# A change to a kernel

A Trainium2 kernel in raw Bass. Each change is traced through the code before it is run; then its result is given, and at the end why.

## The inputs

From the reference program:

~~~python
kernel_name = 'mk_lm_tower_d1_tok_ids1024_r4_0a50e3'
~~~

The reference program's inputs, by name, type and shape:

~~~text
x: int32 [4, 512]
L0_tok_e: float32 [8000, 256]
L0_attn_Wq: float32 [256, 256]
L0_attn_Wk: float32 [256, 256]
L0_attn_Wv: float32 [256, 256]
L0_ffn_W_r: float32 [256, 256]
L0_ffn_W_k: float32 [256, 256]
L0_ffn_W_v: float32 [256, 256]
L0_ffn_mu_r: float32 [256]
L0_ffn_mu_k: float32 [256]
~~~

## The kernel

This version passes the check below.

~~~python
import concourse.bass as bass
from concourse import mybir
from contextlib import ExitStack
F32 = mybir.dt.float32
BF16 = mybir.dt.bfloat16
I32 = mybir.dt.int32
ALU = mybir.AluOpType
ACT = mybir.ActivationFunctionType
AX = mybir.AxisListType
B, T, C = 4, 512, 256
H, D = 16, 16
P = 128
NT = T // P
NC = C // P
GH = 4
NG = H // GH
NH = H // NC
VW = 32
LEAD = 6
SCALE = 1.0 / float(C) ** 0.5
EPS = 1e-5
Q_SLOTS = (0, 0, 0, 1, 1, 2)
K_SLOTS = (0, 1, 2, 0, 1, 0)
NS = len(Q_SLOTS)
KS = NS * D
NM = 3
WQ, WK, WV, WR, WF, WO = range(6)
TASKS = {
    (0, 0): ("fr", 1, -2), (0, 1): ("oT", 2, -1), (1, 0): ("fv", 0, -2), (1, 1): ("xT", 0, 1), (2, 0): ("fv", 1, -2),
    (2, 1): ("mT", 1, 0), (3, 0): ("xT", 1, 1), (3, 1): ("qk", 0, 1), (4, 0): ("qk", 1, 1), (4, 1): ("oT", 3, -1),
    (5, 1): ("qk", 2, 1), (6, 0): ("qk", 3, 1), (6, 1): ("mT", 2, 0), (8, 0): ("v", 0, 1), (8, 1): ("oT", 0, 0),
    (9, 1): ("v", 1, 1), (10, 1): ("mT", 3, 0), (11, 0): ("yT", 0, -1), (11, 1): ("yT", 1, -1), (12, 1): ("oT", 1, 0),
    (13, 1): ("fk", 0, -1), (14, 0): ("fk", 1, -1), (14, 1): ("mT", 0, 1), (15, 0): ("fr", 0, -1),
}
WEIGHT_TASKS = {(11, 0): ("w", WR, 0), (12, 0): ("w", WF, 0), (13, 0): ("w", WO, 0)}
LATER = {(1, 0): (9, 0), (2, 0): (9, 1)}
PER_BATCH = {"oT": NG, "mT": NG, "xT": NC, "qk": 2 * NC, "v": NT // 2, "yT": NC, "fk": NC, "fr": NT // 2,
             "fv": NT // 2}
def build(nc, ids, e, wq, wk, wv, wr, wf, wo, mu, out):
    ctx = ExitStack()
    with ctx:
        def sb(name, shape, dt=F32):
            return ctx.enter_context(nc.sbuf_tensor(name, shape, dt))
        def pb(name, shape, dt=F32):
            return ctx.enter_context(nc.psum_tensor(name, shape, dt))
        def sem(name):
            return ctx.enter_context(nc.semaphore(name))
        q_stack = sb("q_stack", [P, H, T], BF16)
        k_stack = sb("k_stack", [P, H, T], BF16)
        probs = sb("probs", [P, 2 * GH, NT, T])
        v_aug = sb("v_aug", [P, NT, H, VW])
        v_new = sb("v_new", [P, NT, H, D])
        h_all = sb("h_all", [P, B * NT, C])
        xn = sb("xn", [P, NT, C])
        xnT = sb("xnT", [P, NC, T])
        qk_part = sb("qk_part", [P, 2 * NC, 3, T], BF16)
        rest = sb("rest", [P, 2, T])
        pvT = sb("pvT", [P, T])
        attn = sb("attn", [P, NT, C])
        h2 = sb("h2", [P, 2, NT, C])
        yn = sb("yn", [P, NT, C])
        ynT = sb("ynT", [P, NC, T + 1])
        dT = rest
        xrT = sb("xrT", [P, NC, T])
        xkT = sb("xkT", [P, NC, T])
        kaT = sb("kaT", [P, NC, T])
        tanh = sb("tanh", [P, NT, C])
        y = sb("y", [P, NT, C])
        wT = sb("wT", [P, 6, NC, C])
        w_nat = probs[:, 0:1, :, :].rearrange("p a b t -> p (a b t)")[:, 0:3 * NC * C].rearrange(
            "p (m r c) -> p m r c", m=3, r=NC)
        w_nat_mix = {WR: y[:, 0:NC, :], WF: y[:, NC:NT, :], WO: tanh[:, 0:NC, :]}
        ones = sb("ones", [NM, T], BF16)
        mu_c = sb("mu_c", [P, 2, NC])
        id_i = sb("id_i", [P, B * NT], I32)
        id_c = sb("id_c", [P, B * NT], I32)
        id_f = sb("id_f", [P, B * NT])
        id_g = sb("id_g", [P, B * NT])
        known = sb("known", [P, B * NT])
        ident = sb("ident", [P, P])
        ident_b = sb("ident_b", [P, P], BF16)
        stats = sb("stats", [P, 2, NT, 6])
        mean_var = sb("mean_var", [P, 2, NT, 2])
        rstd = sb("rstd", [P, 2, NT])
        half = sb("half", [P, NT])
        neg_max = sb("neg_max", [P, 2, GH, NT])
        m_rest = sb("m_rest", [P, 2, GH * NT])
        m_part = sb("m_part", [P, NM, GH * NT], BF16)
        mT = sb("mT", [NM * GH * NT, P], BF16)
        rden = sb("rden", [P, NT, GH])
        ps_st = [pb(f"ps_st{i}", [P, 2, T]) for i in range(2)]
        ps_mx = [pb(f"ps_mx{i}", [P, T]) for i in range(2)]
        ps_pv = pb("ps_pv", [P, T])
        ps_bg = pb("ps_bg", [P, T])
        w_loaded, ids_loaded, mu_loaded = sem("w_loaded"), sem("ids_loaded"), sem("mu_loaded")
        w_mix_loaded, ones_ready, ones_filled = sem("w_mix_loaded"), sem("ones_ready"), sem("ones_filled")
        gathered = [sem(f"gathered{i}") for i in range(B)]
        ids_ready, ident_zero, ident_ready = sem("ids_ready"), sem("ident_zero"), sem("ident_ready")
        id_step, consts_ready, masked = sem("id_step"), sem("consts_ready"), sem("masked")
        w_psum, w_ready = sem("w_psum"), sem("w_ready")
        st_ready, exp_done = sem("st_ready"), sem("exp_done")
        mx_ready, mx_reduced = sem("mx_ready"), sem("mx_reduced")
        pv_done, pvT_ready = sem("pv_done"), sem("pvT_ready")
        filled = [sem(f"filled{c}") for c in range(NC)]
        m_filled = [sem(f"m_filled{i}") for i in range(2)]
        m_step, m_split = sem("m_step"), sem("m_split")
        v_copied = sem("v_copied")
        part1_ready, rest_ready, part2_ready, rest2_ready, part3_ready = (
            sem("part1_ready"), sem("rest_ready"), sem("part2_ready"), sem("rest2_ready"), sem("part3_ready"))
        ln_stats = [sem("ln1_stats"), sem("ln2_stats")]
        ln_var = [sem("ln1_var"), sem("ln2_var")]
        ln_veps = [sem("ln1_veps"), sem("ln2_veps")]
        ln_rstd = [sem("ln1_rstd"), sem("ln2_rstd")]
        ln_done = [sem("ln1_done"), sem("ln2_done")]
        rden_ready, h2_ready = sem("rden_ready"), sem("h2_ready")
        d_ready, mixed, squared = sem("d_ready"), sem("mixed"), sem("squared")
        y_ready, out_done = sem("y_ready"), sem("out_done")
        start_done = sem("start_done")
        full = {k: sem(f"{k}_full") for k in PER_BATCH}
        taken = {k: sem(f"{k}_taken") for k in PER_BATCH}
        def wait(eng, s, value):
            if not isinstance(value, int) or value > 0:
                eng.wait_ge(s, value)
        def nth(kind, i, b):
            return PER_BATCH[kind] * b + (i + 1)
        def tasks_of(b):
            tasks = {at: (kind, i, b + who) for at, (kind, i, who) in TASKS.items() if 0 <= b + who < B}
            if b == 0:
                tasks |= WEIGHT_TASKS
            if b >= B:
                tasks = {LATER.get(at, at): t for at, t in tasks.items()}
            return dict(sorted(tasks.items()))
        spare = [ps_bg, *(ps_st[i][:, k, :] for i in range(2) for k in range(2))]
        bank_of, occupant_before, latest = {}, {}, {m + 1: ("w", m, 0) for m in (WQ, WK, WV)}
        for b in range(-1, B + 2):
            for n, task in enumerate(tasks_of(b).values()):
                k = 0 if 0 <= b < B else n % len(spare)
                bank_of[task] = spare[k][:, :]
                occupant_before[task] = latest.get(k)
                latest[k] = task
        block = ctx.enter_context(nc.Block())
        def weight_out(copy, m, bank):
            for c in range(NC):
                src = bank[:, c * C:(c + 1) * C]
                dst = wT[:, m, c, :]
                if m in (WQ, WK):
                    src = src.rearrange("p (c h d) -> p c h d", c=NC, h=NH)
                    dst = dst.rearrange("p (c d h) -> p c h d", c=NC, h=NH)
                last = copy(dst, src)
            return last
        @block.sync
        def _(sp):
            nc.sync.dma_start(id_i[:], ids).then_inc(ids_loaded, 16)
            for m, w in ((WQ, wq), (WK, wk), (WV, wv)):
                nc.sync.dma_start(w_nat[:, m, :, :], w.rearrange("(r p) c -> p r c", p=P)).then_inc(w_loaded, 16)
            for m, w in ((WR, wr), (WF, wf), (WO, wo)):
                nc.sync.dma_start(w_nat_mix[m], w.rearrange("(r p) c -> p r c", p=P)
                                  ).then_inc(w_mix_loaded, 16)
            nc.sync.dma_start(mu_c[:], mu).then_inc(mu_loaded, 16)
            sp.wait_ge(ones_ready, 1)
            nc.sync.dma_start(k_stack[KS:KS + NM, :, :], ones[:, :].unsqueeze(1).broadcast_to([NM, H, T])
                              ).then_inc(ones_filled, 16)
            def fill(c, b):
                wait(sp, part3_ready, 2 * NC * b + 2 * c + 2)
                wait(sp, st_ready, 2 * H * (b - 1) + 2 * NH * (c + 1))
                for s in range(NS):
                    for stack, slots, qk in ((q_stack, Q_SLOTS, 0), (k_stack, K_SLOTS, 1)):
                        nc.sync.dma_start(stack[s * D:(s + 1) * D, c * NH:(c + 1) * NH, :],
                                          qk_part[:, 2 * c + qk, slots[s], :]).then_inc(filled[c], 16)
            def fill_max(g, b):
                wait(sp, taken["mT"], nth("mT", g, b))
                wait(sp, st_ready, 2 * H * b + (8 * g + 8 - 2 * H))
                nc.sync.dma_start(q_stack[KS:KS + NM, g * GH:(g + 1) * GH, :], mT[:, :]).then_inc(m_filled[g % 2], 16)
            def iteration(b):
                nxt, cur, prv, prv2 = (0 <= b + who < B for who in (1, 0, -1, -2))
                for j in range(H):
                    if j == 0 and cur:
                        fill(1, b)
                    if j == 3 and cur:
                        fill_max(1, b)
                    if j == 7:
                        if cur:
                            fill_max(2, b)
                    if j == 8 and nxt:
                        fill(0, b + 1)
                    if j == 11 and cur:
                        fill_max(3, b)
                    if j == (3 if cur else 10) and prv2:
                        for i in range(2):
                            wait(sp, y_ready, 2 * (b - 2) + i + 1)
                            rows = out[:, (b - 2) * NT + 2 * i:(b - 2) * NT + 2 * i + 2, :]
                            nc.sync.dma_start(rows, y[:, 2 * i:2 * i + 2, :]).then_inc(out_done, 16)
                    if j == 15 and nxt:
                        fill_max(0, b + 1)
            for b in range(-1, B + 2):
                iteration(b)
            sp.wait_ge(out_done, 2 * 16 * B)
        @block.gpsimd
        def _(pool):
            nc.gpsimd.memset(ident[:], 0.0).then_inc(ident_zero, 1)
            nc.gpsimd.memset(ident_b[:], 0.0).then_inc(ident_zero, 1)
            pool.wait_ge(ident_zero, 2)
            for m in (ident, ident_b):
                nc.gpsimd.affine_select(out=m[:], in_=m[:], compare_op=ALU.not_equal, fill=1.0, base=0,
                                        pattern=[[-1, P]], channel_multiplier=1).then_inc(ident_ready, 1)
            pool.wait_ge(ids_ready, 1)
            def gather(b):
                for t in range(b * NT, (b + 1) * NT):
                    nc.gpsimd.indirect_dma_start(h_all[:, t, :], None, e,
                                                 bass.IndirectOffsetOnAxis(ap=id_c[:, t:t + 1], axis=0)
                                                 ).then_inc(gathered[b], 16)
            gather(0)
            nc.gpsimd.memset(half[:], -0.5).then_inc(consts_ready, 1)
            nc.gpsimd.memset(ynT[:, :, 0:1], 0.0).then_inc(consts_ready, 1)
            pool.wait_ge(consts_ready, 2)
            def rstd_of(ln, b):
                wait(pool, ln_stats[ln], b + 1)
                nc.gpsimd.tensor_scalar(rstd[:, ln, :], mean_var[:, ln, :, 1], EPS, None, ALU.add
                                        ).then_inc(ln_veps[ln], 1)
                wait(pool, ln_veps[ln], b + 1)
                nc.gpsimd.tensor_tensor(rstd[:, ln, :], rstd[:, ln, :], half[:], ALU.pow).then_inc(ln_rstd[ln], 1)
            def split_max(g, b):
                gi = NG * b + g
                wait(pool, mx_reduced, 16 * b + 16 * b * 3 + (16 * g + 16))
                nm = neg_max[:, g % 2, :, :].rearrange("p h t -> p (h t)")
                wait(pool, full["mT"], gi)
                nc.gpsimd.tensor_copy(m_part[:, 0, :], nm).then_inc(m_step, 1)
                wait(pool, m_step, 4 * gi + 1)
                nc.gpsimd.tensor_tensor(m_rest[:, 0, :], nm, m_part[:, 0, :], ALU.subtract).then_inc(m_step, 1)
                wait(pool, m_step, 4 * gi + 2)
                nc.gpsimd.tensor_copy(m_part[:, 1, :], m_rest[:, 0, :]).then_inc(m_step, 1)
                wait(pool, m_step, 4 * gi + 3)
                nc.gpsimd.tensor_tensor(m_rest[:, 1, :], m_rest[:, 0, :], m_part[:, 1, :], ALU.subtract).then_inc(m_step, 1)
                wait(pool, m_step, 4 * gi + 4)
                nc.gpsimd.tensor_copy(m_part[:, 2, :], m_rest[:, 1, :]).then_inc(m_split, 1)
            def third_part(i, b):
                wait(pool, part2_ready, 2 * NC * b + (i + 1))
                nc.gpsimd.tensor_tensor(qk_part[:, i, 2, :], rest[:, i % 2, :], qk_part[:, i, 1, :], ALU.subtract
                                        ).then_inc(part3_ready, 1)
            def iteration(b):
                nxt, cur, prv, prv2 = (0 <= b + who < B for who in (1, 0, -1, -2))
                for j in range(H):
                    if j == 13 and b + 2 < B:
                        rstd_of(0, b + 2)
                    if j == 1 and nxt and not cur:
                        rstd_of(0, b + 1)
                        if not cur:
                            nc.gpsimd.memset(v_aug[:], 1.0).then_inc(consts_ready, 1)
                            pool.wait_ge(consts_ready, 3)
                            gather(1)
                    if j == 3 and cur and b + 2 < B:
                        gather(b + 2)
                    if j in (2, 6, 10) and cur:
                        split_max((j + 2) // 4, b)
                    if j == 14 and nxt:
                        split_max(0, b + 1)
                    if 1 <= j <= NT and cur:
                        kt = j - 1
                        wait(pool, taken["v"], nth("v", kt // 2, b))
                        wait(pool, pv_done, 4 * NG * b + (kt - 3))
                        nc.gpsimd.tensor_copy(v_aug[:, kt, :, 0:D], v_new[:, kt, :, :]).then_inc(v_copied, 1)
                    if j in (5, 7) and nxt:
                        for i in (j - 5, j - 4):
                            third_part(i, b + 1)
                    if j == 6 and prv and cur:
                        wait(pool, taken["oT"], nth("oT", 3, b - 1))
                        wait(pool, y_ready, 2 * (b - 2))
                        nc.gpsimd.tensor_tensor(h2[:, (b - 1) % 2], h_all[:, (b - 1) * NT:b * NT, :], attn[:], ALU.add
                                                ).then_inc(h2_ready, 1)
                    if j == 9 and prv:
                        rstd_of(1, b - 1)
                    if j == 12 and prv and cur:
                        for c in range(NC):
                            wait(pool, taken["yT"], nth("yT", c, b - 1))
                            wait(pool, mixed, 2 * NC * (b - 1))
                            nc.gpsimd.tensor_tensor(dT[:, c, :], ynT[:, c, 1:T + 1], ynT[:, c, 0:T], ALU.subtract
                                                    ).then_inc(d_ready, 1)
                    if j == 15 and prv and cur:
                        for c in range(NC):
                            wait(pool, taken["fk"], nth("fk", c, b - 1))
                            nc.gpsimd.tensor_tensor(kaT[:, c, :], kaT[:, c, :], kaT[:, c, :], ALU.mult
                                                    ).then_inc(squared, 1)
            for b in range(-1, B + 2):
                iteration(b)
        @block.scalar
        def _(act):
            for m in (WQ, WK, WV):
                act.wait_ge(w_psum, m + 1)
                weight_out(nc.scalar.copy, m, spare[m + 1]).then_inc(w_ready, 1)
            def exponentials(b, j, p):
                n = 2 * (H * b + j) + p
                wait(act, st_ready, n + 1)
                if p == 0 and j % GH == 0:
                    wait(act, pv_done, 4 * NG * b + (j - 4))
                nc.scalar.activation(probs[:, j % (2 * GH), 2 * p:2 * p + 2, :], ps_st[p][:, :, :], ACT.Exp,
                                     scale=SCALE).then_inc(exp_done, 1)
            def second_part(i, b):
                wait(act, rest_ready, 2 * NC * b + (i + 1))
                nc.scalar.copy(qk_part[:, i, 1, :], rest[:, i % 2, :]).then_inc(part2_ready, 1)
            def background(task):
                kind, i, b = task
                if kind in ("oT", "fv"):
                    return
                if kind == "w":
                    act.wait_ge(w_psum, i + 1)
                    weight_out(nc.scalar.copy, i, ps_bg).then_inc(w_ready, 1)
                    return
                bank = bank_of[task]
                wait(act, full[kind], nth(kind, i, b))
                if kind == "xT":
                    wait(act, full["v"], 2 * b)
                    nc.scalar.copy(xnT[:, i, :], bank).then_inc(taken[kind], 1)
                if kind == "qk":
                    wait(act, filled[i // 2], 16 * 2 * NS * b)
                    nc.scalar.copy(qk_part[:, i, 0, :], bank).then_inc(part1_ready, 1)
                if kind == "v":
                    wait(act, v_copied, NT * b)
                    nc.scalar.copy(v_new[:, 2 * i:2 * i + 2, :, :].rearrange("p t h d -> p (t h d)"), bank
                                   ).then_inc(taken[kind], 1)
                if kind == "mT":
                    g = NG * b + i
                    wait(act, m_filled[(i + 1) % 2], 16 * (2 * b + (i + 1) // 2))
                    nc.scalar.copy(mT[:], bank[0:NM * GH * NT, 0:P // 2].bitcast(BF16)).then_inc(taken[kind], 1)
                if kind == "yT":
                    wait(act, mixed, 2 * NC * b)
                    nc.scalar.copy(ynT[:, i, 1:T + 1], bank).then_inc(taken[kind], 1)
                if kind == "fk":
                    wait(act, full["fv"], 2 * b)
                    nc.scalar.activation(kaT[:, i, :], bank, ACT.Relu).then_inc(taken[kind], 1)
                if kind == "fr":
                    wait(act, taken["fv"], 2 * b)
                    nc.scalar.activation(tanh[:, 2 * i:2 * i + 2, :].rearrange("p t c -> p (t c)"), bank,
                                         ACT.Tanh, scale=0.5).then_inc(taken[kind], 1)
            def iteration(b):
                nxt, cur, prv, prv2 = (0 <= b + who < B for who in (1, 0, -1, -2))
                tasks = tasks_of(b)
                for j in range(H):
                    done = j // GH - 2 if j % GH == 0 else None
                    if done is not None and (cur if done >= 0 else prv):
                        wait(act, pv_done, 4 * NG * b + (4 * done + 4))
                        wait(act, full["oT"], NG * b + done)
                        nc.scalar.copy(pvT[:], ps_pv[:]).then_inc(pvT_ready, 1)
                    for p in range(2):
                        if cur:
                            exponentials(b, j, p)
                        if (j, p) in tasks:
                            kind, i, whose = tasks[j, p]
                            background(tasks[j, p])
                            if kind == "qk" and not cur:
                                second_part(i, whose)
                        at = (j, 0) if p else (j - 1, 1)
                        if cur and at in tasks and tasks[at][0] == "qk":
                            second_part(*tasks[at][1:])
            for b in range(-1, B + 2):
                iteration(b)
        @block.vector
        def _(dve):
            vocab = e.shape[0]
            dve.wait_ge(ids_loaded, 16)
            nc.vector.tensor_copy(id_f[:], id_i[:]).then_inc(id_step, 1)
            dve.wait_ge(id_step, 1)
            nc.vector.tensor_scalar(id_g[:], id_f[:], 0.0, float(vocab - 1), ALU.max, ALU.min).then_inc(id_step, 1)
            dve.wait_ge(id_step, 2)
            nc.vector.tensor_copy(id_c[:], id_g[:]).then_inc(ids_ready, 1)
            nc.vector.tensor_tensor(known[:], id_f[:], id_g[:], ALU.is_equal).then_inc(id_step, 1)
            dve.wait_ge(id_step, 3)
            nc.vector.memset(ones[:], 1.0).then_inc(ones_ready, 1)
            def mask(b, t):
                dve.wait_ge(gathered[b], 16 * NT)
                n = b * NT + t
                nc.vector.tensor_scalar(h_all[:, n, :], h_all[:, n, :], known[:, n:n + 1], None, ALU.mult
                                        ).then_inc(masked, 1)
                dve.wait_ge(masked, n + 1)
            def ln_statistics(ln, b, t):
                src = h_all[:, b * NT + t, :] if ln == 0 else h2[:, b % 2, t, :]
                nc.vector.bn_stats(stats[:, ln, t, :], src).then_inc(ln_var[ln], 1)
            def ln_aggregate(ln, b):
                wait(dve, ln_var[ln], NT * (b + 1))
                for t in range(NT):
                    last = nc.vector.bn_aggr(mean_var[:, ln, t, :], stats[:, ln, t, :])
                last.then_inc(ln_stats[ln], 1)
            def ln_apply(ln, b, tiles):
                wait(dve, ln_rstd[ln], b + 1)
                wait(dve, full["xT" if ln == 0 else "yT"], NC * b)
                for t in tiles:
                    src = h_all[:, b * NT + t, :] if ln == 0 else h2[:, b % 2, t, :]
                    nc.vector.tensor_scalar((xn, yn)[ln][:, t, :], src, mean_var[:, ln, t, 0:1],
                                            rstd[:, ln, t:t + 1], ALU.subtract, ALU.mult).then_inc(ln_done[ln], 1)
            def maxima(b, head, g, tiles):
                for t in tiles:
                    n = 4 * H * b + (4 * head + t)
                    wait(dve, mx_ready, n + 1)
                    if head % GH == 0 and t == 0:
                        wait(dve, m_split, NG * b + (g - 1))
                    nc.vector.tensor_reduce(neg_max[:, g % 2, head % GH, t:t + 1], ps_mx[t % 2][:], AX.X, ALU.max,
                                            negate=True).then_inc(mx_reduced, 1)
            def background(task, cur):
                kind, i, b = task
                bank = bank_of[task]
                if kind == "qk":
                    n = 2 * NC * b + i
                    wait(dve, part1_ready, n + 1)
                    wait(dve, part3_ready, n - 1)
                    nc.vector.tensor_tensor(rest[:, i % 2, :], bank, qk_part[:, i, 0, :], ALU.subtract
                                            ).then_inc(rest_ready, 1)
                if kind == "oT":
                    wait(dve, full["oT"], nth("oT", i, b))
                    sums = bank.rearrange("p (t h w) -> p t h w", t=NT, h=GH)
                    wait(dve, taken["oT"], NG * b + i)
                    nc.vector.reciprocal(rden[:], sums[:, :, :, D]).then_inc(rden_ready, 1)
                    wait(dve, rden_ready, NG * b + (i + 1))
                    if i == 0:
                        wait(dve, h2_ready, b)
                    dst = attn[:, :, i * GH * D:(i + 1) * GH * D].rearrange("p t (h d) -> p t h d", h=GH)
                    nc.vector.tensor_tensor(dst, sums[:, :, :, 0:D], rden[:, :, :].unsqueeze(3).broadcast_to([P, NT, GH, D]),
                                            ALU.mult).then_inc(taken["oT"], 1)
                if kind == "fv":
                    wait(dve, full["fv"], nth("fv", i, b))
                    wait(dve, taken["fr"], nth("fr", i, b))
                    wait(dve, out_done, 16 * 2 * b)
                    flat = lambda a: a[:, 2 * i:2 * i + 2, :].rearrange("p t c -> p (t c)")
                    nc.vector.scalar_tensor_tensor(flat(y), flat(tanh), 1.0, bank, ALU.add, ALU.mult
                                                   ).then_inc(taken["fv"], 1)
                    wait(dve, taken["fv"], nth("fv", i, b))
                    nc.vector.scalar_tensor_tensor(flat(y), flat(y), 0.5, flat(h2[:, b % 2]), ALU.mult, ALU.add
                                                   ).then_inc(y_ready, 1)
                if kind == "fk" and not cur:
                    wait(dve, taken["fk"], nth("fk", i, b))
                    nc.vector.tensor_tensor(kaT[:, i, :], kaT[:, i, :], kaT[:, i, :], ALU.mult).then_inc(squared, 1)
            def mix(m, dst, b):
                wait(dve, full["fr"], 2 * b)
                for c in range(NC):
                    wait(dve, d_ready, NC * b + (c + 1))
                    nc.vector.scalar_tensor_tensor(dst[:, c, :], dT[:, c, :], mu_c[:, m, c:c + 1],
                                                   ynT[:, c, 0:T], ALU.mult, ALU.add).then_inc(mixed, 1)
            def iteration(b):
                nxt, cur, prv, prv2 = (0 <= b + who < B for who in (1, 0, -1, -2))
                tasks = tasks_of(b)
                for j in range(H):
                    head, ahead = (j + LEAD) % H, (j + LEAD) // H
                    todo = [0, 1, 2, 3] if (nxt if ahead else cur) else []
                    if b < 0 and j == 0:
                        for t in range(NT):
                            mask(0, t)
                            ln_statistics(0, 0, t)
                        ln_aggregate(0, 0)
                    if j in (9, 11) and b + 2 < B:
                        for t in (j - 9, j - 8):
                            mask(b + 2, t)
                            ln_statistics(0, b + 2, t)
                    if j == 11 and b + 2 < B:
                        ln_aggregate(0, b + 2)
                    if j < 2 and nxt:
                        ln_apply(0, b + 1, (2 * j, 2 * j + 1))
                    if j == 7 and prv:
                        if not cur:
                            wait(dve, taken["oT"], nth("oT", 3, b - 1))
                            wait(dve, y_ready, 2 * (b - 2))
                            nc.vector.tensor_tensor(h2[:, (b - 1) % 2], h_all[:, (b - 1) * NT:b * NT, :], attn[:], ALU.add
                                                    ).then_inc(h2_ready, 1)
                        wait(dve, h2_ready, b)
                    if j in (7, 8) and prv:
                        for t in (2 * (j - 7), 2 * (j - 7) + 1):
                            ln_statistics(1, b - 1, t)
                    if j == 8 and prv:
                        ln_aggregate(1, b - 1)
                    for p in range(2):
                        if todo:
                            maxima(b + ahead, head, head // GH, todo[2 * p:2 * p + 1])
                        if (j, p) in tasks:
                            background(tasks[j, p], cur)
                        if j == 10 and prv:
                            ln_apply(1, b - 1, (2 * p, 2 * p + 1))
                        if todo:
                            maxima(b + ahead, head, head // GH, todo[2 * p + 1:2 * p + 2])
                    if j == 12 and prv:
                        if not cur:
                            for c in range(NC):
                                wait(dve, taken["yT"], nth("yT", c, b - 1))
                                nc.vector.tensor_tensor(dT[:, c, :], ynT[:, c, 1:T + 1], ynT[:, c, 0:T], ALU.subtract
                                                        ).then_inc(d_ready, 1)
                        wait(dve, mu_loaded, 16)
                        mix(1, xkT, b - 1)
                    if j == (13 if cur else 12) and prv:
                        mix(0, xrT, b - 1)
            for b in range(-1, B + 2):
                iteration(b)
        @block.tensor
        def _(pe):
            def transpose_weight(m, src, bank):
                for c in range(NC):
                    for r in range(NC):
                        last = nc.tensor.transpose(bank[:, c * C + r * P:c * C + (r + 1) * P],
                                                   src[:, r, c * P:(c + 1) * P], ident[:])
                last.then_inc(w_psum, 1)
            pe.wait_ge(ident_ready, 2)
            for m in (WQ, WK, WV):
                pe.wait_ge(w_loaded, 3 * 16)
                transpose_weight(m, w_nat[:, m], spare[m + 1])
            def scores_transposed(b, j, p):
                n = 2 * (H * b + j) + p
                if p == 0 and j % GH == 0:
                    g = j // GH
                    wait(pe, m_filled[g % 2], 16 * (2 * b + (g // 2 + 1)))
                wait(pe, exp_done, n - 1)
                for i in range(2):
                    kt = 2 * p + i
                    last = nc.tensor.matmul(ps_st[p][:, i, :], k_stack[0:KS + NM, j, kt * P:(kt + 1) * P],
                                            q_stack[0:KS + NM, j, :], start=True, stop=True)
                last.then_inc(st_ready, 1)
            def scores_for_max(b, head, tiles):
                if head % NH == 0 and tiles[0] == 0:
                    wait(pe, filled[head // NH], 16 * 2 * NS * (b + 1))
                for t in tiles:
                    n = 4 * H * b + (4 * head + t)
                    wait(pe, mx_reduced, n - 1)
                    nc.tensor.matmul(ps_mx[t % 2][:], q_stack[0:KS, head, t * P:(t + 1) * P], k_stack[0:KS, head, :],
                                     start=True, stop=True).then_inc(mx_ready, 1)
            def weighted_sums(b, g, kt):
                gi = NG * b + g
                if kt == 0:
                    wait(pe, exp_done, 8 * gi + 8)
                    wait(pe, pvT_ready, gi)
                wait(pe, v_copied, NT * b + (kt + 1))
                for h in range(GH):
                    last = nc.tensor.matmul(ps_pv[h * VW:(h + 1) * VW, :], v_aug[:, kt, g * GH + h, :],
                                            probs[:, (g % 2) * GH + h, kt, :], start=(kt == 0), stop=(kt == NT - 1),
                                            tile_position=(0, h * VW))
                last.then_inc(pv_done, 1)
            def background(task):
                kind, i, b = task
                bank = bank_of[task]
                mm, last = nc.tensor.matmul, None
                if kind == "w":
                    wait(pe, w_mix_loaded, 3 * 16)
                    transpose_weight(i, w_nat_mix[i], bank)
                    return
                if kind in ("xT", "yT"):
                    ln = 0 if kind == "xT" else 1
                    wait(pe, ln_done[ln], NT * (b + 1))
                    for t in range(NT):
                        last = nc.tensor.transpose(bank[:, t * P:(t + 1) * P], (xn, yn)[ln][:, t, i * P:(i + 1) * P],
                                                   ident[:])
                if kind == "qk":
                    wait(pe, taken["xT"], NC * (b + 1))
                    wait(pe, w_ready, WV + 1)
                    tile, m = i // 2, (WQ, WK)[i % 2]
                    for c in range(NC):
                        last = mm(bank[:], wT[:, m, c, tile * P:(tile + 1) * P], xnT[:, c, :],
                                  start=(c == 0), stop=(c == NC - 1))
                if kind == "v":
                    for t in range(2):
                        for c in range(NC):
                            tok = 2 * i + t
                            last = mm(bank[:, t * C:(t + 1) * C], xnT[:, c, tok * P:(tok + 1) * P], wT[:, WV, c, :],
                                      start=(c == 0), stop=(c == NC - 1))
                if kind == "mT":
                    wait(pe, m_split, NG * b + (i + 1))
                    last = nc.tensor.transpose(bank[0:NM * GH * NT, 0:P // 2].bitcast(BF16),
                                               m_part[:, :, :].rearrange("p a n -> p (a n)"), ident_b[:])
                if kind == "oT":
                    wait(pe, pvT_ready, NG * b + (i + 1))
                    for t in range(NT):
                        last = nc.tensor.transpose(bank[:, t * P:(t + 1) * P], pvT[:, t * P:(t + 1) * P], ident[:])
                if kind == "fk":
                    wait(pe, mixed, 2 * NC * b + NC)
                    wait(pe, w_ready, 6)
                    for c in range(NC):
                        last = mm(bank[:], wT[:, WF, c, i * P:(i + 1) * P], xkT[:, c, :],
                                  start=(c == 0), stop=(c == NC - 1))
                if kind == "fr":
                    wait(pe, mixed, 2 * NC * (b + 1))
                    for t in range(2):
                        for c in range(NC):
                            tok = 2 * i + t
                            last = mm(bank[:, t * C:(t + 1) * C], xrT[:, c, tok * P:(tok + 1) * P], wT[:, WR, c, :],
                                      start=(c == 0), stop=(c == NC - 1))
                if kind == "fv":
                    wait(pe, squared, NC * (b + 1))
                    for t in range(2):
                        for c in range(NC):
                            tok = 2 * i + t
                            last = mm(bank[:, t * C:(t + 1) * C], kaT[:, c, tok * P:(tok + 1) * P], wT[:, WO, c, :],
                                      start=(c == 0), stop=(c == NC - 1))
                last.then_inc(full[kind], 1)
            def out_of_bank(task):
                kind, i, b = task
                if kind == "w":
                    wait(pe, w_ready, i + 1)
                else:
                    wait(pe, rest_ready if kind == "qk" else taken[kind], nth(kind, i, b))
            def iteration(b):
                nxt, cur, prv, prv2 = (0 <= b + who < B for who in (1, 0, -1, -2))
                tasks = tasks_of(b)
                if b == 0:
                    for task in tasks_of(-1).values():
                        out_of_bank(task)
                    pe.wait_ge(ones_filled, 16)
                    pe.wait_ge(consts_ready, 3)
                for j in range(H):
                    head, ahead = (j + LEAD) % H, (j + LEAD) // H
                    def task_at(place):
                        task = tasks.get((j, place))
                        if task is not None:
                            if occupant_before[task] is not None:
                                out_of_bank(occupant_before[task])
                            background(task)
                    def maximum(t):
                        if nxt if ahead else cur:
                            scores_for_max(b + ahead, head, (t,))
                    if cur:
                        scores_transposed(b, j, 0)
                    maximum(0)
                    task_at(0)
                    maximum(1)
                    if cur:
                        scores_transposed(b, j, 1)
                    maximum(2)
                    g = j // GH - 1
                    if cur if g >= 0 else prv:
                        weighted_sums(b + (0 if g >= 0 else -1), g % NG, j % GH)
                    task_at(1)
                    maximum(3)
            for b in range(-1, B + 2):
                iteration(b)
def kernel(x, L0_tok_e, L0_attn_Wq, L0_attn_Wk, L0_attn_Wv, L0_ffn_W_r, L0_ffn_W_k, L0_ffn_W_v, L0_ffn_mu_r,
           L0_ffn_mu_k):
    import numpy as np
    import concourse.bacc as bacc
    from concourse.bass_utils import run_bass_kernel_spmd
    nc = bacc.Bacc("TRN2", target_bir_lowering=False, num_devices=1)
    arrays = {
        "ids": np.ascontiguousarray(np.asarray(x).reshape(B * NT, P).T),
        "e": np.asarray(L0_tok_e),
        "wq": np.asarray(L0_attn_Wq), "wk": np.asarray(L0_attn_Wk), "wv": np.asarray(L0_attn_Wv),
        "wr": np.asarray(L0_ffn_W_r), "wf": np.asarray(L0_ffn_W_k), "wo": np.asarray(L0_ffn_W_v),
        "mu": np.ascontiguousarray(np.stack([np.asarray(L0_ffn_mu_r), np.asarray(L0_ffn_mu_k)])
                                   .reshape(2, NC, P).transpose(2, 0, 1)),
    }
    args = [nc.dram_tensor(n, a.shape, mybir.dt.from_np(a.dtype), kind="ExternalInput").ap()
            for n, a in arrays.items()]
    out = nc.dram_tensor("out", (B * NT * P, C), F32, kind="ExternalOutput").ap()
    build(nc, *args, out.rearrange("(n p) c -> p n c", p=P))
    r = run_bass_kernel_spmd(nc, [arrays], core_ids=[0])
    return np.asarray(r.results[0]["out"]).reshape(B, T, C)
~~~

## The check

Each version is built for the chip and then run in the instruction-level simulator with its race detector on. The run must end, and the outputs must be finite and agree with the reference within bounds. A version can fail by a data race, a semaphore race, a deadlock, NaN or inf, wrong values, a read of memory that it has not written, or a refusal by the build. The simulator fills memory that was never written with NaN and refuses most reads of bytes that still belong to an earlier tile.

## Change 1, to the kernel above

~~~diff
--- before.py
+++ after.py
@@ -26,14 +26,23 @@
 NM = 3
 WQ, WK, WV, WR, WF, WO = range(6)
 TASKS = {
-    (0, 0): ("fr", 1, -2), (0, 1): ("oT", 2, -1), (1, 0): ("fv", 0, -2), (1, 1): ("xT", 0, 1), (2, 0): ("fv", 1, -2),
-    (2, 1): ("mT", 1, 0), (3, 0): ("xT", 1, 1), (3, 1): ("qk", 0, 1), (4, 0): ("qk", 1, 1), (4, 1): ("oT", 3, -1),
-    (5, 1): ("qk", 2, 1), (6, 0): ("qk", 3, 1), (6, 1): ("mT", 2, 0), (8, 0): ("v", 0, 1), (8, 1): ("oT", 0, 0),
-    (9, 1): ("v", 1, 1), (10, 1): ("mT", 3, 0), (11, 0): ("yT", 0, -1), (11, 1): ("yT", 1, -1), (12, 1): ("oT", 1, 0),
-    (13, 1): ("fk", 0, -1), (14, 0): ("fk", 1, -1), (14, 1): ("mT", 0, 1), (15, 0): ("fr", 0, -1),
+    (0, 0): ("fr", 0, -2), (0, 1): ("oT", 2, -1), (1, 0): ("fr", 1, -2), (1, 1): ("xT", 0, 1), (2, 0): ("xT", 1, 1),
+    (2, 1): ("mT", 1, 0), (3, 0): ("qk", 0, 1), (4, 0): ("qk", 1, 1), (4, 1): ("oT", 3, -1), (5, 0): ("fv", 0, -2),
+    (6, 0): ("qk", 2, 1), (6, 1): ("mT", 2, 0), (7, 0): ("qk", 3, 1), (8, 0): ("fv", 1, -2), (8, 1): ("oT", 0, 0),
+    (9, 0): ("v", 0, 1), (10, 1): ("mT", 3, 0), (11, 0): ("v", 1, 1), (12, 0): ("yT", 0, -1), (12, 1): ("yT", 1, -1),
+    (13, 1): ("oT", 1, 0), (14, 0): ("fk", 0, -1), (14, 1): ("mT", 0, 1), (15, 0): ("fk", 1, -1),
 }
-WEIGHT_TASKS = {(11, 0): ("w", WR, 0), (12, 0): ("w", WF, 0), (13, 0): ("w", WO, 0)}
-LATER = {(1, 0): (9, 0), (2, 0): (9, 1)}
+EXTRAS = {
+    (0, 0): ("apply1", 0, 1), (0, 1): ("apply1", 1, 1), (0, 2): ("apply1", 2, 1), (0, 3): ("apply1", 3, 1),
+    (6, 3): ("stats2", 0, -1), (7, 1): ("stats2", 1, -1), (7, 3): ("stats2", 2, -1), (9, 0): ("stats2", 3, -1),
+    (9, 1): ("aggr2", 0, -1), (9, 2): ("stats1", 0, 2), (10, 2): ("stats1", 1, 2),
+    (11, 0): ("apply2", 0, -1), (11, 1): ("apply2", 1, -1), (11, 2): ("apply2", 2, -1), (11, 3): ("apply2", 3, -1),
+    (12, 2): ("stats1", 2, 2), (13, 0): ("stats1", 3, 2), (13, 2): ("aggr1", 0, 2),
+    (13, 3): ("mix_k", 0, -1), (14, 0): ("mix_k", 1, -1), (14, 2): ("mix_r", 0, -1), (15, 0): ("mix_r", 1, -1),
+}
+EXTRAS_AHEAD = {(8, q): ("stats1", q, 2) for q in range(NT)} | {(9, 0): ("aggr1", 0, 2)}
+WEIGHT_TASKS = {(5, 0): ("w", WR, 0), (12, 0): ("w", WF, 0), (15, 0): ("w", WO, 0)}
+LATER = {(5, 0): (9, 0), (8, 0): (9, 1)}
 PER_BATCH = {"oT": NG, "mT": NG, "xT": NC, "qk": 2 * NC, "v": NT // 2, "yT": NC, "fk": NC, "fr": NT // 2,
              "fv": NT // 2}
 def build(nc, ids, e, wq, wk, wv, wr, wf, wo, mu, out):
@@ -113,7 +122,8 @@
         ln_rstd = [sem("ln1_rstd"), sem("ln2_rstd")]
         ln_done = [sem("ln1_done"), sem("ln2_done")]
         rden_ready, h2_ready = sem("rden_ready"), sem("h2_ready")
-        d_ready, mixed, squared = sem("d_ready"), sem("mixed"), sem("squared")
+        d_ready, squared = sem("d_ready"), sem("squared")
+        mixed = [sem("mixed_r"), sem("mixed_k")]
         y_ready, out_done = sem("y_ready"), sem("out_done")
         start_done = sem("start_done")
         full = {k: sem(f"{k}_full") for k in PER_BATCH}
@@ -130,6 +140,12 @@
             if b >= B:
                 tasks = {LATER.get(at, at): t for at, t in tasks.items()}
             return dict(sorted(tasks.items()))
+        def extras_of(b):
+            extras = {at: (kind, i, b + who) for at, (kind, i, who) in EXTRAS.items() if 0 <= b + who < B}
+            if b < 0:
+                extras = {at: x for at, x in extras.items() if x[0] != "stats1" and x[0] != "aggr1"}
+                extras |= {at: (kind, i, b + who) for at, (kind, i, who) in EXTRAS_AHEAD.items()}
+            return extras
         spare = [ps_bg, *(ps_st[i][:, k, :] for i in range(2) for k in range(2))]
         bank_of, occupant_before, latest = {}, {}, {m + 1: ("w", m, 0) for m in (WQ, WK, WV)}
         for b in range(-1, B + 2):
@@ -240,7 +256,7 @@
             def iteration(b):
                 nxt, cur, prv, prv2 = (0 <= b + who < B for who in (1, 0, -1, -2))
                 for j in range(H):
-                    if j == 13 and b + 2 < B:
+                    if j == (14 if cur else 9) and b + 2 < B:
                         rstd_of(0, b + 2)
                     if j == 1 and nxt and not cur:
                         rstd_of(0, b + 1)
@@ -259,20 +275,21 @@
                         wait(pool, taken["v"], nth("v", kt // 2, b))
                         wait(pool, pv_done, 4 * NG * b + (kt - 3))
                         nc.gpsimd.tensor_copy(v_aug[:, kt, :, 0:D], v_new[:, kt, :, :]).then_inc(v_copied, 1)
-                    if j in (5, 7) and nxt:
-                        for i in (j - 5, j - 4):
+                    if j in (5, 8) and nxt:
+                        for i in (0, 1) if j == 5 else (2, 3):
                             third_part(i, b + 1)
                     if j == 6 and prv and cur:
                         wait(pool, taken["oT"], nth("oT", 3, b - 1))
                         wait(pool, y_ready, 2 * (b - 2))
                         nc.gpsimd.tensor_tensor(h2[:, (b - 1) % 2], h_all[:, (b - 1) * NT:b * NT, :], attn[:], ALU.add
                                                 ).then_inc(h2_ready, 1)
-                    if j == 9 and prv:
+                    if j == 10 and prv:
                         rstd_of(1, b - 1)
-                    if j == 12 and prv and cur:
+                    if j == 13 and prv and cur:
                         for c in range(NC):
                             wait(pool, taken["yT"], nth("yT", c, b - 1))
-                            wait(pool, mixed, 2 * NC * (b - 1))
+                            wait(pool, mixed[0], NC * (b - 1))
+                            wait(pool, mixed[1], NC * (b - 1))
                             nc.gpsimd.tensor_tensor(dT[:, c, :], ynT[:, c, 1:T + 1], ynT[:, c, 0:T], ALU.subtract
                                                     ).then_inc(d_ready, 1)
                     if j == 15 and prv and cur:
@@ -322,7 +339,8 @@
                     wait(act, m_filled[(i + 1) % 2], 16 * (2 * b + (i + 1) // 2))
                     nc.scalar.copy(mT[:], bank[0:NM * GH * NT, 0:P // 2].bitcast(BF16)).then_inc(taken[kind], 1)
                 if kind == "yT":
-                    wait(act, mixed, 2 * NC * b)
+                    wait(act, mixed[0], NC * b)
+                    wait(act, mixed[1], NC * b)
                     nc.scalar.copy(ynT[:, i, 1:T + 1], bank).then_inc(taken[kind], 1)
                 if kind == "fk":
                     wait(act, full["fv"], 2 * b)
@@ -427,62 +445,55 @@
                 if kind == "fk" and not cur:
                     wait(dve, taken["fk"], nth("fk", i, b))
                     nc.vector.tensor_tensor(kaT[:, i, :], kaT[:, i, :], kaT[:, i, :], ALU.mult).then_inc(squared, 1)
-            def mix(m, dst, b):
-                wait(dve, full["fr"], 2 * b)
-                for c in range(NC):
-                    wait(dve, d_ready, NC * b + (c + 1))
-                    nc.vector.scalar_tensor_tensor(dst[:, c, :], dT[:, c, :], mu_c[:, m, c:c + 1],
-                                                   ynT[:, c, 0:T], ALU.mult, ALU.add).then_inc(mixed, 1)
+            def mix(m, dst, c, b):
+                wait(dve, mu_loaded, 16)
+                wait(dve, full["fk"] if m else full["fr"], 2 * b)
+                wait(dve, d_ready, NC * b + (c + 1))
+                nc.vector.scalar_tensor_tensor(dst[:, c, :], dT[:, c, :], mu_c[:, m, c:c + 1],
+                                               ynT[:, c, 0:T], ALU.mult, ALU.add).then_inc(mixed[m], 1)
+            def extra(kind, i, b):
+                if kind == "stats1":
+                    mask(b, i)
+                    ln_statistics(0, b, i)
+                if kind == "stats2":
+                    if i == 0:
+                        wait(dve, h2_ready, b + 1)
+                    ln_statistics(1, b, i)
+                if kind in ("aggr1", "aggr2"):
+                    ln_aggregate(0 if kind == "aggr1" else 1, b)
+                if kind in ("apply1", "apply2"):
+                    ln_apply(0 if kind == "apply1" else 1, b, (i,))
+                if kind == "mix_k":
+                    mix(1, xkT, i, b)
+                if kind == "mix_r":
+                    mix(0, xrT, i, b)
             def iteration(b):
-                nxt, cur, prv, prv2 = (0 <= b + who < B for who in (1, 0, -1, -2))
-                tasks = tasks_of(b)
+                nxt, cur, prv = (0 <= b + who < B for who in (1, 0, -1))
+                tasks, extras = tasks_of(b), extras_of(b)
                 for j in range(H):
                     head, ahead = (j + LEAD) % H, (j + LEAD) // H
-                    todo = [0, 1, 2, 3] if (nxt if ahead else cur) else []
                     if b < 0 and j == 0:
                         for t in range(NT):
                             mask(0, t)
                             ln_statistics(0, 0, t)
                         ln_aggregate(0, 0)
-                    if j in (9, 11) and b + 2 < B:
-                        for t in (j - 9, j - 8):
-                            mask(b + 2, t)
-                            ln_statistics(0, b + 2, t)
-                    if j == 11 and b + 2 < B:
-                        ln_aggregate(0, b + 2)
-                    if j < 2 and nxt:
-                        ln_apply(0, b + 1, (2 * j, 2 * j + 1))
-                    if j == 7 and prv:
-                        if not cur:
-                            wait(dve, taken["oT"], nth("oT", 3, b - 1))
-                            wait(dve, y_ready, 2 * (b - 2))
-                            nc.vector.tensor_tensor(h2[:, (b - 1) % 2], h_all[:, (b - 1) * NT:b * NT, :], attn[:], ALU.add
-                                                    ).then_inc(h2_ready, 1)
-                        wait(dve, h2_ready, b)
-                    if j in (7, 8) and prv:
-                        for t in (2 * (j - 7), 2 * (j - 7) + 1):
-                            ln_statistics(1, b - 1, t)
-                    if j == 8 and prv:
-                        ln_aggregate(1, b - 1)
-                    for p in range(2):
-                        if todo:
-                            maxima(b + ahead, head, head // GH, todo[2 * p:2 * p + 1])
-                        if (j, p) in tasks:
-                            background(tasks[j, p], cur)
-                        if j == 10 and prv:
-                            ln_apply(1, b - 1, (2 * p, 2 * p + 1))
-                        if todo:
-                            maxima(b + ahead, head, head // GH, todo[2 * p + 1:2 * p + 2])
-                    if j == 12 and prv:
-                        if not cur:
-                            for c in range(NC):
-                                wait(dve, taken["yT"], nth("yT", c, b - 1))
-                                nc.vector.tensor_tensor(dT[:, c, :], ynT[:, c, 1:T + 1], ynT[:, c, 0:T], ALU.subtract
-                                                        ).then_inc(d_ready, 1)
-                        wait(dve, mu_loaded, 16)
-                        mix(1, xkT, b - 1)
-                    if j == (13 if cur else 12) and prv:
-                        mix(0, xrT, b - 1)
+                    if j == 6 and prv and not cur:
+                        wait(dve, taken["oT"], nth("oT", 3, b - 1))
+                        wait(dve, y_ready, 2 * (b - 2))
+                        nc.vector.tensor_tensor(h2[:, (b - 1) % 2], h_all[:, (b - 1) * NT:b * NT, :], attn[:], ALU.add
+                                                ).then_inc(h2_ready, 1)
+                    if j == 13 and prv and not cur:
+                        for c in range(NC):
+                            wait(dve, taken["yT"], nth("yT", c, b - 1))
+                            nc.vector.tensor_tensor(dT[:, c, :], ynT[:, c, 1:T + 1], ynT[:, c, 0:T], ALU.subtract
+                                                    ).then_inc(d_ready, 1)
+                    for q in range(NT):
+                        if nxt if ahead else cur:
+                            maxima(b + ahead, head, head // GH, (q,))
+                        if q in (0, 2) and (j, q // 2) in tasks:
+                            background(tasks[j, q // 2], cur)
+                        if (j, q) in extras:
+                            extra(*extras[j, q])
             for b in range(-1, B + 2):
                 iteration(b)
         @block.tensor
@@ -563,13 +574,13 @@
                     for t in range(NT):
                         last = nc.tensor.transpose(bank[:, t * P:(t + 1) * P], pvT[:, t * P:(t + 1) * P], ident[:])
                 if kind == "fk":
-                    wait(pe, mixed, 2 * NC * b + NC)
+                    wait(pe, mixed[1], NC * (b + 1))
                     wait(pe, w_ready, 6)
                     for c in range(NC):
                         last = mm(bank[:], wT[:, WF, c, i * P:(i + 1) * P], xkT[:, c, :],
                                   start=(c == 0), stop=(c == NC - 1))
                 if kind == "fr":
-                    wait(pe, mixed, 2 * NC * (b + 1))
+                    wait(pe, mixed[0], NC * (b + 1))
                     for t in range(2):
                         for c in range(NC):
                             tok = 2 * i + t
~~~

### Trace

1. Hunks in order.
   - `TASKS`: the background schedule moves. `fr` 0/1 go to (0,0)/(1,0) and `fv` 0/1 to (5,0)/(8,0), for batch b-2. `xT` 1, `qk`, `v`, `yT`, `oT` 1 and `fk` shift.
   - `EXTRAS`, `EXTRAS_AHEAD`, `extras_of`: DVE layer-norm and mix work is placed by (j, q).
   - `WEIGHT_TASKS`, `LATER`: new places for the weight tasks, new keys for the tail `fv` tasks.
   - `mixed` splits into two semaphores, one per mix.
   - gpsimd: `rstd_of(0)` at 14 or 9, `third_part` at 5 and 8, `rstd_of(1)` at 10, `dT` at 13.
   - scalar: the `yT` waits use both `mixed` semaphores.
   - vector: `mix` is per c, plus `extra` and a loop over q.
   - tensor: `fk` waits `mixed[1]`, `fr` waits `mixed[0]`.
   - The sync block has no hunk.

2. Do the moved keys collide? At b=0 the keys (5,0), (12,0), (15,0) carry who -2, -1, -1, so they are filtered by `0 <= b + who < B` and the weights have them alone. For b=4 and b=5, `LATER` sends `fv` to (9,0) and (9,1); `v` at (9,0) has who 1 and is filtered there. In iteration -1 only who 1 tasks exist, nine of them over five banks. Weight order stays WR, WF, WO, so `w_psum` reaches 4, 5, 6 as `act.wait_ge(w_psum, i + 1)` needs. No collision.

3. Are the weight sources overwritten too soon? WR and WF sit in `y`, WO in `tanh`. The first write of `tanh` is `fr` of batch 0 in iteration 2, and of `y` is `fv` in iteration 2. The PE reads of them are in iteration 0, and `fk` waits `w_ready` 6 in iteration 1 before anything derived from them. Closed.

4. Does layer norm 1 still order? Iteration -1: batch 0 apply at (0,q), batch 1 stats at (8,q), `aggr1` at (9,0), gpsimd `rstd_of(0, 1)` at j=9 waiting `ln_stats[0]` 2. `gather(1)` was issued at gpsimd j=1, and `mask` waits `gathered[b]` at 64. In iteration 0: stats for batch 2 run from (9,2) to (13,0), aggregate at (13,2), `rstd_of` at 14. The old `rstd` readers on DVE precede the aggregate on a strict FIFO engine, and gpsimd waits for its increment. Closed.

5. Does layer norm 2 order? `stats2` 0 waits `h2_ready, b + 1`, with b the batch, which equals the old count for iteration b+1. Gpsimd writes `h2` at j=6; in iteration 4 DVE writes it at j=6 itself, then waits on the same semaphore. `aggr2` at (9,1), rstd at gpsimd 10, apply at 11, PE `yT` at 12. Closed.

6. The split mix. For batch 0 in iteration 1: ACT copies `yT` at 12, gpsimd writes `dT` at 13, and DVE runs `mix_k` at (13,3) and (14,0). PE at (14,0) waits `mixed[1]` 2. Can DVE get there? It first needs `maxima` for q=0 of j=14, and PE issued `maximum(0)` before `task_at(0)`. Yes. `mix_r` follows at (14,2), (15,0), and `fr` at (0,0) of the next iteration waits `mixed[0]` 2. `xkT` reuse waits `full["fk"]` 2b and `xrT` reuse waits `full["fr"]` 2b. `dT` aliases `rest`: gpsimd's last reads of `rest` are at j=8, and DVE rewrites `rest` at (3,0) after its own mixes. Closed.

7. The `qk` parts: `rest[i % 2]` for i=2 waits `part3_ready, n - 1` = 1 at batch 0, met by gpsimd j=5; i=3 waits 2, also j=5. Third parts 2 and 3 at j=8 follow `qk` at 6 and 7. `fill(0, b+1)` needs only part3 count 4b'+2. Closed.

8. `fv` now comes late. Who waits for `y_ready`? Gpsimd j=6 waits `2 * (b - 2)`, which only covers batches up to b-3, finished one iteration before. Closed there. The unchanged sync code, however, says `if j == (3 if cur else 10) and prv2:` and inside it `wait(sp, y_ready, 2 * (b - 2) + i + 1)`.

9. Iteration 2, the first with `cur` and `prv2` both true. At sync j=3, `fill_max(1, 2)` is issued, then the waits are `y_ready` 1 and `y_ready` 2. `y_ready` is incremented only by the second DVE instruction of `fv`. Batch 0's `fv` 0 is at (5,0) and `fv` 1 at (8,0) of this same iteration. Until `y_ready` is 2, sync's stream cannot reach j=7, where `fill_max(2, b)` stands.

10. Can PE reach (8,0) without `fill_max(2, 2)`? In PE's loop at j=8, `scores_transposed(b, j, 0)` comes before `task_at(0)`. For j=8, g=2, it runs `wait(pe, m_filled[g % 2], 16 * (2 * b + (g // 2 + 1)))`, that is `m_filled[0]` at 16*(4+2)=96. The increments on `m_filled[0]` are by `fill_max(0, .)` and `fill_max(2, .)`: batches 0 and 1 give 64, `fill_max(0, 2)` gives 80. The sixth, `fill_max(2, 2)`, is the one behind the sync wait.

11. Could the j=5 step save it? `fv` 0 raises `y_ready` to 1: PE passes j=4 since `fill_max(1, 2)` was issued ahead of the wait, and `squared` came from iteration 1. Sync sends the first half, then stands at `y_ready` 2. PE stands at `m_filled[0]` 96 with `fv` 1 behind it. The engines' streams are in order, so the cycle is sync → DVE `fv` 1 → PE `fv` 1 matmul → PE `scores_transposed` → sync. Nothing else increments either semaphore. The old table had `fv` at (1,0) and (2,0), ahead of any score needing `fill_max(2)`.

12. Does anything fail earlier, in iterations -1 to 1? Steps 2 to 7 found orders for the moved accesses there. `tanh` reuse by `fr` waits `taken["fv"]`, and `kaT` reuse by `fk` waits `full["fv"]`, both counts of earlier batches. No earlier race appears.

13. Forecast: a hang in iteration 2 on every schedule, with sync at `y_ready` 2 and PE at `m_filled[0]` 96. No second fault ranks above it.

Verdict before the run: it deadlocks (chance of passing: 2 in 100).

### Result

The version deadlocked.

~~~text
DeadlockException: Deadlock detected!
simulate(): machine quiescent with 6 timeline(s) still parked — deadlock:
  Core 0: PE waits for SP, SP waits for DVE, DVE waits for PE.
  Core 0: PE is stuck at I-3332 (EventSemaphore, just before kernel.py:519): m_filled0 (Sem126) is 80 and must be >= 96. SP I-176 (DMACopy, kernel.py:189) would add 16, but comes 2 instructions after I-173, where SP is stuck; 2 more instructions would add to it.
  Core 0: SP is stuck at I-173 (DMACopy, kernel.py:208): y_ready (Sem152) is 1 and must be >= 2. DVE I-1844 (TensorScalarPtr, kernel.py:443) would add 1, but comes 3 instructions after I-1839, where DVE is stuck; 6 more instructions would add to it.
  Core 0: DVE is stuck at I-1839 (TensorReduce, kernel.py:413): mx_ready (Sem120) is 184 and must be >= 185. PE I-3336 (Matmult, kernel.py:528) would add 1, but comes 3 instructions after I-3332, where PE is stuck; 71 more instructions would add to it.
  Core 0: ACT is stuck at I-993 (EventSemaphore, just before kernel.py:312): st_ready (Sem118) is 80 and must be >= 81. PE I-3334 (Matmult, kernel.py:519) would add 1, but comes 2 instructions after I-3332, where PE is stuck; 47 more instructions would add to it.
  Core 0: PL is stuck at I-515 (EventSemaphore, just before kernel.py:243): mx_reduced (Sem121) is 184 and must be >= 192. DVE I-1839 (TensorReduce, kernel.py:413) would add 1, but DVE is stuck at it; 71 more instructions would add to it.
~~~

## Trying a fix

Steps 8 to 11 found it: SP at y_ready 1 of 2, PE at m_filled0 80 of 96. Output must follow `fv` 1, hence j=10. Similarly, in iteration 4 DVE's (14,0) `fk` waits before the `mix_k` 1 that PE needs; extras must go first.

~~~diff
--- before.py
+++ after.py
@@ -202,5 +202,5 @@
                     if j == 11 and cur:
                         fill_max(3, b)
-                    if j == (3 if cur else 10) and prv2:
+                    if j == 10 and prv2:
                         for i in range(2):
                             wait(sp, y_ready, 2 * (b - 2) + i + 1)
@@ -491,8 +491,8 @@
                         if nxt if ahead else cur:
                             maxima(b + ahead, head, head // GH, (q,))
+                        if (j, q) in extras:
+                            extra(*extras[j, q])
                         if q in (0, 2) and (j, q // 2) in tasks:
                             background(tasks[j, q // 2], cur)
-                        if (j, q) in extras:
-                            extra(*extras[j, q])
             for b in range(-1, B + 2):
                 iteration(b)
~~~

At j=10 SP has issued `fill_max(2, b)` and `fill(0, b + 1)`, while `fill_max(3, b)` is first needed at j=12, so `fv` 1 can finish. With extras first, `mixed[1]` reaches 8 before DVE waits for `taken["fk"]` 7. The swap touches every shared place, but those extras wait only on work of earlier places. The remaining risk is a race that the hang hid in iterations 2 to 5. Chance of passing: 87 in 100.

The patched version passed the check.

The pass confirms that, with both hunks, all iterations end with no race or deadlock in the simulator; it was not run on a chip. Moving the output wait to j=10 cures the reported cycle, but the first half, ready after (5,0), gives up leaving before `fill(0, b + 1)`. The extras hunk follows from the code; no run tested either hunk alone. The rest of the change stays.

## Why change 1 failed

The rule comes from the code: each engine runs its stream in order, so a wait must not stand ahead of an instruction in its own stream that the awaited work needs. The old table protected these lines by placing `fv` at (1,0) and (2,0), before any score that needs `fill_max(2, b)`. The same rule holds for DVE in iteration 4: there the old code ran both `xkT` mixes at j=12, before the `fk` waits. A chip would hang too: the Trainium skill's page on debugging hangs names unsatisfiable semaphore waits as a cause.

The trace in hindsight. The forecast was right. Steps 9 to 11 decided it, and the message bears them out. Step 6 is false in its `Closed`, because it follows the mix only with `cur` true. In iteration 4, where `cur` is false, the order at (14,0) on DVE closes a second cycle, with PE's `fk` 0. No run reported this one: it lies behind the first and is read from the code. The patched version removes it by running the extras before `background`. The first result also shows that iterations -1 to 1 end without an earlier report, as step 12 expected. The moved work after the stop in iteration 2 first ran in the patched version, which passed.

To carry over. When tasks move to later places in a static schedule, check every engine's stream for a wait on their result, whether it still stands at the old place or moved too, and see what that stream must issue afterwards for the moved task to be reached and to run. Follow the first and last iterations too, where conditions such as `cur` give an engine other work.
